# A change to a kernel

A Trainium2 kernel in raw Bass. Each change is traced through the code before it is run; then its result is given, and at the end why.

## The inputs

The reference program's inputs, by name, type and shape:

~~~text
r_dense: float32 [2048, 13]
r_sparse_idx: int32 [2048, 26]
L0_rec_emb_tables: float32 [26, 12500, 64]
L0_rec_dw1: float32 [13, 64]
L0_rec_db1: float32 [64]
L0_rec_dw2: float32 [64, 64]
L0_rec_db2: float32 [64]
L0_rec_ow1: float32 [2079, 512]
L0_rec_ob1: float32 [512]
L0_rec_ow2: float32 [512, 256]
L0_rec_ob2: float32 [256]
L0_rec_ow3: float32 [256, 128]
L0_rec_ob3: float32 [128]
L0_rec_ow4: float32 [128, 1]
L0_rec_ob4: float32 [1]
~~~

## The kernel

This version passes the check below. Lines that stand in the diff are not repeated here, as marked.

~~~python
from contextlib import ExitStack
import numpy as np
import concourse.bass as bass
from concourse import mybir
F32 = mybir.dt.float32
I32 = mybir.dt.int32
U32 = mybir.dt.uint32
# ... lines 8 to 16 stand in the diff
    idx: bass.AP,
    first: bass.AP,
    table: bass.AP,
    dw1: bass.AP,
    dw2: bass.AP,
    ow1: bass.AP,
    ow1_pairs: bass.AP,
    ow2: bass.AP,
    ow3: bass.AP,
    ow4: bass.AP,
    biases: bass.AP,
    ident: bass.AP,
    out: bass.AP,
    V: int,
):
# ... lines 32 to 51 stand in the diff
        def psum(name, shape):
            return ctx.enter_context(nc.psum_tensor(name, shape, F32))
# ... lines 54 to 73 stand in the diff
        dw1_sb = sb("dw1_sb", [ND, D])
        dw2_sb = sb("dw2_sb", [D, D])
        w1_sb = sb("w1_sb", [P, NP, H1])
        w1d_sb = sb("w1d_sb", [D, H1])
        w1p_sb = sb("w1p_sb", [PR, PC, H1])
# ... lines 79 to 136 stand in the diff
            sp.dma_start(ident_sb[:], ident).then_inc(ident_in, 16)
            for n, (a, b) in enumerate(GROUPS):
                sp.dma_start(w1_sb[:, a:b, :], w1_dram[:, a:b, :]).then_inc(w1_in[n], 16)
            sp.dma_start(w1d_sb[:], ow1[0:D, :]).then_inc(w1x_in, 16)
            sp.dma_start(w1p_sb[:], ow1_pairs.rearrange("(c r) n -> r c n", r=PR)).then_inc(w1x_in, 16)
# ... lines 142 to 171 stand in the diff
                else:
# ... lines 173 to 244 stand in the diff
            act.dma_start(bias_sb[:], biases).then_inc(dense_w_in, 16)
            act.dma_start(dense_sb[:], dense_t).then_inc(dense_w_in, 16)
            act.dma_start(dw1_sb[:], dw1).then_inc(dense_w_in, 16)
            act.dma_start(dw2_sb[:], dw2).then_inc(dense_w_in, 16)
            act.wait_ge(dense_w_in, 4 * 16)
            for c in range(B // CHUNK):
                cols = slice(c * CHUNK, (c + 1) * CHUNK)
                act.wait_ge(dense1_done, c + 1)
                nc.scalar.activation(dense_h[:, cols], gram_ps[0:D, c, :], ACT.Relu,
                                     bias=bias_sb[0:D, DB1:DB1 + 1]).then_inc(dense_h_ready, 1)
            for c in range(B // CHUNK):
                cols = slice(c * CHUNK, (c + 1) * CHUNK)
                act.wait_ge(dense2_done, c + 1)
# ... lines 258 to 312 stand in the diff
            for c in range(B // CHUNK):
                nc.tensor.matmul(gram_ps[0:D, c, :], dw1_sb[:], dense_sb[:, c * CHUNK:(c + 1) * CHUNK],
                                 start=True, stop=True).then_inc(dense1_done, 1)
            for c in range(B // CHUNK):
                pe.wait_ge(dense_h_ready, c + 1)
# ... lines 318 to 471 stand in the diff
    for f in range(n):
        for g in range(f + 1, n):
            number[f, g] = len(number)
    order = []
    for s in range(slots):
        for d in range(1, deltas + 1):
            f, g = emb_of_slot[s], emb_of_slot[(s + d) % slots]
            order.append(number[min(f, g), max(f, g)])
    return order
def kernel(**inputs):
    import numpy as _np
    import concourse.bacc as _bacc
    from concourse import mybir as _mybir
    from concourse.bass_utils import run_bass_kernel_spmd as _run
    x = {k.removeprefix("L0_rec_"): _np.asarray(v) for k, v in inputs.items()}
# ... lines 487 to 504 stand in the diff
        "first_dram": _np.stack([base, idx[:, 0]], axis=1),
        "table_dram": x["emb_tables"].reshape(NF * V, D),
        "dw1_dram": x["dw1"],
        "dw2_dram": x["dw2"],
        "ow1_dram": x["ow1"],
        "ow1_pairs_dram": ow1_pairs,
        "ow2_dram": x["ow2"],
        "ow3_dram": x["ow3"],
        "ow4_dram": x["ow4"],
        "biases_dram": biases,
        "ident_dram": _np.eye(P, dtype=_np.float32),
    }
    arrays = {k: _np.ascontiguousarray(v) for k, v in arrays.items()}
    nc = _bacc.Bacc("TRN2", target_bir_lowering=False, num_devices=1)
    args = [nc.dram_tensor(k, a.shape, _mybir.dt.from_np(a.dtype), kind="ExternalInput").ap()
            for k, a in arrays.items()]
    args.append(nc.dram_tensor("out_dram", (B, 1), F32, kind="ExternalOutput").ap())
    kernel_body(nc, *args, V)
    r = _run(nc, [arrays], core_ids=[0])
    return r.results[0]["out_dram"]
~~~

## The check

Each version is built for the chip and then run in the instruction-level simulator with its race detector on. The run must end, and the outputs must be finite and agree with the reference within bounds. A version can fail by a data race, a semaphore race, a deadlock, NaN or inf, wrong values, a read of memory that it has not written, or a refusal by the build. The simulator fills memory that was never written with NaN and refuses most reads of bytes that still belong to an earlier tile.

## Change 1, to the kernel above

~~~diff
--- before.py
+++ after.py
@@ -8,9 +8,9 @@
 ALU = mybir.AluOpType
 ACT = mybir.ActivationFunctionType
 P = 128
-TILES = 2
-GRAM_PARTS = 8
 GROUPS = [(0, 4), (4, 8), (8, 12), (12, 13)]
+HALVES = [(0, 8), (8, 13)]
+BATCH = 4
 def kernel_body(
     nc: bass.Bass,
     dense_t: bass.AP,
@@ -32,20 +32,25 @@
     ND, B = dense_t.shape
     D = dw1.shape[1]
     H1, H2, H3 = ow1.shape[1], ow2.shape[1], ow3.shape[1]
-    N = TILES * P
-    MACROS = B // N
-    NF = idx.shape[2] // TILES
+    TILES = B // P
+    NF = idx.shape[2]
     NP = NF // 2
     SLOTS = NF + 1
     NDELTA = (SLOTS - 1) // 2
+    NPAIR = SLOTS * NDELTA
     QUAD = 32
     PC = 3
-    PR = SLOTS // PC * NDELTA
+    PR = ow1_pairs.shape[0] // PC
     M1, M2 = H1 // P, H2 // P
     CHUNK = 512
-    COLS = TILES * NF
-    BANK_OUTS = [(0, 1), (2, 3)]
-    assert SLOTS % PC == 0 and PR <= P and 2 * D == P and H3 == P and GROUPS[-1][1] == NP
+    RING = 4
+    NG = len(GROUPS)
+    N = BATCH * P
+    BATCHES = TILES // BATCH
+    SETS = P // QUAD
+    HALF = QUAD // 2
+    GCOLS = SETS * SLOTS
+    assert PR * PC >= NPAIR + 1 and PR <= P and 2 * D == P and H3 == P and H1 == CHUNK and GROUPS[-1][1] == NP
     with ExitStack() as ctx:
         def sb(name, shape, dt=F32):
             return ctx.enter_context(nc.sbuf_tensor(name, shape, dt))
@@ -54,20 +59,21 @@
         def sem(name):
             return ctx.enter_context(nc.semaphore(name))
         tr_ps = psum("tr_ps", [P, 2, CHUNK])
-        l1_ps = psum("l1_ps", [P, 2, CHUNK])
-        gram_ps = psum("gram_ps", [P, 2 * TILES, CHUNK])
-        SMALL = 2
-        idx_raw = sb("idx_raw", [P, MACROS, COLS], I32)
-        first_sb = sb("first_sb", [P, 2, COLS], I32)
-        wrap = sb("wrap", [P, MACROS, COLS])
-        idx_f = sb("idx_f", [P, MACROS, COLS])
-        all_rows = sb("all_rows", [P, (MACROS + 1) * COLS], U32)
+        gram_ps = psum("gram_ps", [P, SETS, CHUNK])
+        l1_ps = psum("l1_ps", [P, CHUNK])
+        top_ps = psum("top_ps", [P, CHUNK])
+        first_sb = sb("first_sb", [P, 2, NF], I32)
+        idx_raw = sb("idx_raw", [P, TILES, NF], I32)
+        wrap = sb("wrap", [P, TILES, NF])
+        idx_f = sb("idx_f", [P, TILES, NF])
         rows = sb("rows", [P, TILES, NF], U32)
-        emb = sb("emb", [P, TILES, NP, 2 * D])
-        feat = sb("feat", [P, QUAD, N])
-        gram_b = sb("gram_b", [P, TILES, SLOTS + NDELTA, QUAD])
-        pairs_b = sb("pairs_b", [P, TILES, SLOTS, NDELTA])
-        pairs = sb("pairs", [PR, PC, N])
+        emb = sb("emb", [P, RING, NP, 2 * D])
+        feat = [sb(f"feat{i}", [P, NP, P]) for i in range(2)]
+        slots = [sb(f"slots{i}", [D, QUAD, SETS, QUAD]) for i in range(2)]
+        gram_c = sb("gram_c", [P, QUAD, SLOTS])
+        gram_b = sb("gram_b", [P, SLOTS + NDELTA, QUAD])
+        pairs_b = sb("pairs_b", [P, PC * PR])
+        pairs = sb("pairs", [PR, PC, P])
         dense_sb = sb("dense_sb", [ND, B])
         dense_h = sb("dense_h", [D, B])
         dense_e = sb("dense_e", [D, B])
@@ -79,58 +85,60 @@
         w2_sb = sb("w2_sb", [P, M1, H2])
         w3_sb = sb("w3_sb", [P, M2, H3])
         w4_sb = sb("w4_sb", [P, 1])
-        bias_sb = sb("bias_sb", [P, 10])
+        bias_sb = sb("bias_sb", [P, 6])
         ident_sb = sb("ident_sb", [P, P])
-        h1 = sb("h1", [P, M1, N])
+        h1 = sb("h1", [P, H1])
+        h1t = [sb(f"h1t{i}", [P, M1, N]) for i in range(2)]
         h2 = sb("h2", [P, M2, N])
         h3 = sb("h3", [P, N])
         y = sb("y", [1, B])
-        OB1, OB2, OB3 = 0, M1, M1 + M2
-        DB1, DB2, OB4 = OB3 + 1, OB3 + 2, OB3 + 3
+        OB2, OB3, DB1, DB2, OB4 = 0, M2, M2 + 1, M2 + 2, M2 + 3
         first_in = sem("first_in")
         idx_in = sem("idx_in")
-        gather_turn = sem("gather_turn")
-        gram_turn = sem("gram_turn")
         dense_w_in = sem("dense_w_in")
         ident_in = sem("ident_in")
-        w1_in = [sem(f"w1_in{n}") for n in range(len(GROUPS))]
+        w1_in = [sem(f"w1_in{n}") for n in range(NG)]
         w1x_in = sem("w1x_in")
         w234_in = sem("w234_in")
-        gathered = [[sem(f"gathered{t}_{n}") for n in range(NP)] for t in range(TILES)]
+        gathered = [[sem(f"gathered{r}_{n}") for n in range(NG)] for r in range(RING)]
         out_stored = sem("out_stored")
         idx_step = sem("idx_step")
-        rows_done = sem("rows_done")
         rows_in = sem("rows_in")
-        zeros_in = sem("zeros_in")
-        gram_turned = sem("gram_turned")
-        dve_evac = sem("dve_evac")
-        h1_dve = sem("h1_dve")
-        h2_dve = sem("h2_dve")
-        h3_ready = sem("h3_ready")
+        consts_in = sem("consts_in")
+        dense1_done = sem("dense1_done")
+        dense2_done = sem("dense2_done")
         dense_h_ready = sem("dense_h_ready")
         dense_e_ready = sem("dense_e_ready")
-        dense_in = sem("dense_in")
-        act_evac = sem("act_evac")
+        transposed = sem("transposed")
+        feat_act = sem("feat_act")
+        feat_dve = sem("feat_dve")
+        dense_slot = sem("dense_slot")
+        slots_act = sem("slots_act")
+        slots_dve = sem("slots_dve")
+        gram_done = sem("gram_done")
+        gram_act = sem("gram_act")
+        gram_dve = sem("gram_dve")
+        gram_turned = sem("gram_turned")
         gram_ext = sem("gram_ext")
         pairs_picked = sem("pairs_picked")
-        h1_act = sem("h1_act")
+        pairs_turned = sem("pairs_turned")
+        pairs_in = sem("pairs_in")
+        l1_done = sem("l1_done")
+        h1_ready = sem("h1_ready")
+        h1_turned = sem("h1_turned")
+        h1t_ready = sem("h1t_ready")
+        l2_done = sem("l2_done")
         h2_act = sem("h2_act")
+        h2_dve = sem("h2_dve")
+        l3_done = sem("l3_done")
+        h3_ready = sem("h3_ready")
+        l4_done = sem("l4_done")
         y_ready = sem("y_ready")
-        dense1_done = sem("dense1_done")
-        dense2_done = sem("dense2_done")
-        transposed = sem("transposed")
-        gram_done = sem("gram_done")
-        pairs_done = sem("pairs_done")
-        l1_done = sem("l1_done")
-        l2_done = sem("l2_done")
-        l3_done = sem("l3_done")
-        l4_done = sem("l4_done")
-        TR_A, TR_B = [1, 2, 3, 4], [5, 6, 7, 8]
-        EV_A, EV_B = [1, 1, 2, 2], [3, 3, 5, 4]
-        EV_PAIRS = [4, 5]
-        TR_N, EV_N = 8, 5
         w1_dram = ow1[D:D + NP * P, :].rearrange("(k p) n -> p k n", p=P)
         block = ctx.enter_context(nc.Block())
+        def closes(t):
+            b, late = divmod(t - BATCH - 1, BATCH)
+            return b if late == 0 and 0 <= b < BATCHES - 1 else None
         @block.sync
         def _(sp):
             sp.dma_start(first_sb[:], first).then_inc(first_in, 16)
@@ -142,30 +150,25 @@
             sp.dma_start(w2_sb[:], ow2.rearrange("(k p) n -> p k n", p=P)).then_inc(w234_in, 16)
             sp.dma_start(w3_sb[:], ow3.rearrange("(k p) n -> p k n", p=P)).then_inc(w234_in, 16)
             sp.dma_start(w4_sb[:], ow4).then_inc(w234_in, 16)
-            sp.wait_ge(y_ready, MACROS)
+            sp.wait_ge(y_ready, BATCHES)
             sp.dma_start(out.rearrange("b o -> o b"), y[:]).then_inc(out_stored, 16)
             sp.wait_ge(out_stored, 16)
         @block.gpsimd
         def _(pool):
-            def gather(t):
-                for k in range(NP):
-                    for e in range(2):
-                        c = 2 * k + e
+            for t in range(TILES):
+                pool.wait_ge(rows_in, min(t, 1) + 1)
+                if t >= 1:
+                    pool.wait_ge(transposed, (t - 1) * NG + 2)
+                for n, (a, b) in enumerate(GROUPS):
+                    for c in range(2 * a, 2 * b):
                         pool.indirect_dma_start(
-                            out=emb[:, t, k, e * D:(e + 1) * D], out_offset=None, in_=table,
+                            out=emb[:, t % RING, c // 2, c % 2 * D:(c % 2 + 1) * D], out_offset=None, in_=table,
                             in_offset=bass.IndirectOffsetOnAxis(ap=rows[:, t, c:c + 1], axis=0),
-                        ).then_inc(gathered[t][k], 16)
-            with pool.Fori(0, MACROS) as m:
-                for t in range(TILES):
-                    pool.wait_ge(rows_in, m * TILES + t + 1)
-                    pool.sem_inc(gather_turn, 1)
-                    gather(t)
+                        ).then_inc(gathered[t % RING][n], 16)
         @block.vector
         def _(dve):
-            def next_rows(m, t):
-                nc.vector.tensor_copy(rows[:, t, :], all_rows[:, bass.ds(m * COLS + t * NF, NF)]).then_inc(rows_in, 1)
             step = 0
-            for a, b in ((0, 1), (1, MACROS)):
+            for a, b in ((0, 1), (1, TILES)):
                 if a == 0:
                     dve.wait_ge(first_in, 16)
                     r = first_sb[:, 1:2, :]
@@ -173,72 +176,80 @@
                     dve.wait_ge(idx_in, 16)
                     r = idx_raw[:, a:b, :]
                 w, f = wrap[:, a:b, :], idx_f[:, a:b, :]
-                base = first_sb[:, 0:1, :].to_broadcast([P, b - a, COLS])
+                base = first_sb[:, 0:1, :].to_broadcast([P, b - a, NF])
                 nc.vector.tensor_scalar(w, r, 0.0, float(V), ALU.is_lt, ALU.mult).then_inc(idx_step, 1)
                 dve.wait_ge(idx_step, step + 1)
                 nc.vector.scalar_tensor_tensor(out=f, in0=r, scalar=float(-V), in1=w,
                                                op0=ALU.max, op1=ALU.add).then_inc(idx_step, 1)
                 dve.wait_ge(idx_step, step + 2)
-                if a == 0:
-                    for t in range(TILES):
-                        cols = slice(t * NF, (t + 1) * NF)
-                        nc.vector.scalar_tensor_tensor(out=rows[:, t, :], in0=f[:, 0, cols], scalar=float(V - 1),
-                                                       in1=base[:, 0, cols], op0=ALU.min,
-                                                       op1=ALU.add).then_inc(rows_in, 1)
-                else:
-                    nc.vector.scalar_tensor_tensor(
-                        out=all_rows[:, a * COLS:b * COLS].rearrange("p (m c) -> p m c", c=COLS), in0=f,
-                        scalar=float(V - 1), in1=base, op0=ALU.min, op1=ALU.add).then_inc(rows_done, 1)
+                nc.vector.scalar_tensor_tensor(out=rows[:, a:b, :], in0=f, scalar=float(V - 1), in1=base,
+                                               op0=ALU.min, op1=ALU.add).then_inc(rows_in, 1)
                 step += 2
-            nc.vector.memset(all_rows[:, MACROS * COLS:], 0).then_inc(rows_done, 1)
-            nc.vector.memset(feat[0:D, SLOTS:QUAD, :], 0.0).then_inc(zeros_in, 1)
-            def evac_features(m, t, n):
+            for i in range(2):
+                nc.vector.memset(slots[i][:, :, :, SLOTS:QUAD], 0.0).then_inc(consts_in, 1)
+            nc.vector.memset(pairs_b[:, NPAIR:NPAIR + 1], 1.0).then_inc(consts_in, 1)
+            nc.vector.memset(pairs_b[:, NPAIR + 1:PC * PR], 0.0).then_inc(consts_in, 1)
+            dve.wait_ge(dense_w_in, 4 * 16)
+            def evac_features(t, n):
                 a, b = GROUPS[n]
-                cols = slice(t * P, (t + 1) * P)
                 src = tr_ps[:, n % 2, 0:(b - a) * P].rearrange("p (k c) -> p k c", c=P)
-                dve.wait_ge(transposed, m * TR_N + (TR_A, TR_B)[t][n])
-                nc.vector.tensor_copy(feat[:, a:b, cols], src)
-                nc.vector.tensor_copy(feat[0:D, NP + a:NP + b, cols], src[D:P]).then_inc(dve_evac, 1)
-            def turn_gram(m, t):
-                dve.wait_ge(gram_done, m * TILES + t + 1)
-                src = gram_ps[:, 2 * t:2 * t + 2, :].rearrange("p k (j g) -> p g (k j)", g=QUAD)[:, 0:SLOTS, :]
-                nc.vector.transpose(gram_b[:, t, 0:SLOTS, :], src).then_inc(gram_turned, 1)
-            def hidden2(m):
-                dve.wait_ge(l2_done, (m + 1) * M2)
-                nc.vector.tensor_scalar(h2[:, 1, :], gram_ps[:, SMALL + 1, 0:N], bias_sb[:, OB2 + 1:OB2 + 2], 0.0,
+                dve.wait_ge(transposed, t * NG + n + 1)
+                if n == NG - 1 and t >= 1:
+                    dve.wait_ge(pairs_turned, t)
+                nc.vector.tensor_copy(feat[t % 2][:, a:b, :], src).then_inc(feat_dve, 1)
+            def odd_slots(t, h):
+                a, b = HALVES[h]
+                src = feat[t % 2][D:P, a:b, :].rearrange("p k (c i) -> p i c k", i=QUAD)
+                dve.wait_ge(feat_act, 2 * t + h + 1)
+                dve.wait_ge(feat_dve, 2 * t + h + 1)
+                nc.vector.tensor_copy(slots[t % 2][:, :, :, NP + a:NP + b], src).then_inc(slots_dve, 1)
+            def pairs_copy(t):
+                dve.wait_ge(pairs_turned, t + 1)
+                nc.vector.tensor_copy(pairs[:], tr_ps[0:PR, 1, P:P + PC * P].rearrange(
+                    "p (c b) -> p c b", b=P)).then_inc(pairs_in, 1)
+            def hidden1_turn(t):
+                dve.wait_ge(h1_turned, t + 1)
+                c = t % BATCH * P
+                nc.vector.tensor_copy(h1t[t // BATCH % 2][:, :, c:c + P],
+                                      top_ps[:].rearrange("p (m b) -> p m b", b=P)).then_inc(h1t_ready, 1)
+            def gram_copies(t, half):
+                dve.wait_ge(gram_done, 2 * t + half + 1)
+                for q in (2, 3):
+                    src = gram_ps[q * QUAD:(q + 1) * QUAD, :, q * SLOTS:q * SLOTS + (SETS - 1) * GCOLS + SLOTS]
+                    src = bass.AP(tensor=src.tensor, offset=src.offset,
+                                  ap=[src.ap[0], [CHUNK, SETS], [GCOLS, SETS], [1, SLOTS]])
+                    last = nc.vector.tensor_copy(
+                        gram_c[q * QUAD:(q + 1) * QUAD, half * HALF:(half + 1) * HALF, :].rearrange(
+                            "p (k r) g -> p k r g", r=SETS), src)
+                last.then_inc(gram_dve, 1)
+            def turn_gram(t):
+                dve.wait_ge(gram_act, 2 * t + 2)
+                dve.wait_ge(gram_dve, 2 * t + 2)
+                nc.vector.transpose(gram_b[:, 0:SLOTS, :],
+                                    gram_c[:].rearrange("p i g -> p g i")).then_inc(gram_turned, 1)
+            def hidden2(b):
+                dve.wait_ge(l2_done, b * M2 + 2)
+                nc.vector.tensor_scalar(h2[:, 1, :], top_ps[:], bias_sb[:, OB2 + 1:OB2 + 2], 0.0,
                                         ALU.add, ALU.max).then_inc(h2_dve, 1)
-            def hidden3(m):
-                dve.wait_ge(l3_done, m + 1)
-                nc.vector.tensor_scalar(h3[:], gram_ps[:, SMALL, 0:N], bias_sb[:, OB3:OB3 + 1], 0.0,
-                                        ALU.add, ALU.max).then_inc(h3_ready, 1)
-            def body(m, before):
-                evac_features(m, 0, 1)
-                if before is not None:
-                    hidden2(before)
-                evac_features(m, 0, 3)
-                if before is not None:
-                    hidden3(before)
-                next_rows(m + 1, 0)
-                turn_gram(m, 0)
-                evac_features(m, 1, 1)
-                evac_features(m, 1, 3)
-                next_rows(m + 1, 1)
-                turn_gram(m, 1)
-                dve.wait_ge(pairs_done, m * TILES + 2)
-                nc.vector.tensor_copy(pairs[:, :, P:2 * P],
-                                      tr_ps[0:PR, 1, 0:PC * P].rearrange("p (c b) -> p c b", b=P)).then_inc(dve_evac, 1)
-                dve.wait_ge(l1_done, m * 2 + 2)
-                for j in (2, 3):
-                    last = nc.vector.tensor_scalar(h1[:, j, :], l1_ps[:, 1, (j - 2) * N:(j - 1) * N],
-                                                   bias_sb[:, OB1 + j:OB1 + j + 1], 0.0, ALU.add, ALU.max)
-                last.then_inc(h1_dve, 1)
-            dve.wait_ge(dense_w_in, 4 * 16)
-            dve.wait_ge(rows_done, 2)
-            body(0, None)
-            with dve.Fori(1, MACROS) as m:
-                body(m, m - 1)
-            hidden2(MACROS - 1)
-            hidden3(MACROS - 1)
+            for t in range(TILES + 2):
+                if t < TILES:
+                    evac_features(t, 1)
+                    odd_slots(t, 0)
+                if t >= 2:
+                    hidden1_turn(t - 2)
+                if t < TILES:
+                    evac_features(t, 3)
+                if 1 <= t <= TILES:
+                    pairs_copy(t - 1)
+                if t < TILES:
+                    odd_slots(t, 1)
+                    gram_copies(t, 0)
+                    gram_copies(t, 1)
+                if closes(t) is not None:
+                    hidden2(closes(t))
+                if t < TILES:
+                    turn_gram(t)
+            hidden2(BATCHES - 1)
         @block.scalar
         def _(act):
             act.dma_start(idx_raw[:], idx).then_inc(idx_in, 16)
@@ -258,55 +269,76 @@
                 nc.scalar.activation(dense_e[:, cols], gram_ps[0:D, c, :], ACT.Relu,
                                      bias=bias_sb[0:D, DB2:DB2 + 1]).then_inc(dense_e_ready, 1)
             act.wait_ge(dense_e_ready, B // CHUNK)
-            def evac_features(m, t, n):
+            def evac_features(t, n):
                 a, b = GROUPS[n]
-                cols = slice(t * P, (t + 1) * P)
                 src = tr_ps[:, n % 2, 0:(b - a) * P].rearrange("p (k c) -> p k c", c=P)
-                act.wait_ge(transposed, m * TR_N + (TR_A, TR_B)[t][n])
-                nc.scalar.copy(feat[:, a:b, cols], src)
-                nc.scalar.copy(feat[0:D, NP + a:NP + b, cols], src[D:P]).then_inc(act_evac, 1)
-            def pick_pairs(m, t):
-                act.wait_ge(gram_turned, m * TILES + t + 1)
-                nc.scalar.copy(gram_b[:, t, SLOTS:SLOTS + NDELTA, SLOTS - NDELTA:SLOTS],
-                               gram_b[:, t, 0:NDELTA, SLOTS - NDELTA:SLOTS]).then_inc(gram_ext, 1)
-                act.wait_ge(gram_ext, m * TILES + t + 1)
-                flat = gram_b[:, t, :, :].rearrange("p g f -> p (g f)")
+                act.wait_ge(transposed, t * NG + n + 1)
+                nc.scalar.copy(feat[t % 2][:, a:b, :], src).then_inc(feat_act, 1)
+            def even_slots(t, h):
+                a, b = HALVES[h]
+                src = feat[t % 2][0:D, a:b, :].rearrange("p k (c i) -> p i c k", i=QUAD)
+                act.wait_ge(feat_act, 2 * t + h + 1)
+                act.wait_ge(feat_dve, 2 * t + h + 1)
+                nc.scalar.copy(slots[t % 2][:, :, :, a:b], src).then_inc(slots_act, 1)
+            def gram_copies(t, half):
+                act.wait_ge(gram_done, 2 * t + half + 1)
+                for q in (0, 1):
+                    src = gram_ps[q * QUAD:(q + 1) * QUAD, :, q * SLOTS:q * SLOTS + (SETS - 1) * GCOLS + SLOTS]
+                    src = bass.AP(tensor=src.tensor, offset=src.offset,
+                                  ap=[src.ap[0], [CHUNK, SETS], [GCOLS, SETS], [1, SLOTS]])
+                    last = nc.scalar.copy(
+                        gram_c[q * QUAD:(q + 1) * QUAD, half * HALF:(half + 1) * HALF, :].rearrange(
+                            "p (k r) g -> p k r g", r=SETS), src)
+                last.then_inc(gram_act, 1)
+            def pick_pairs(t):
+                act.wait_ge(gram_turned, t + 1)
+                nc.scalar.copy(gram_b[:, SLOTS:SLOTS + NDELTA, SLOTS - NDELTA:SLOTS],
+                               gram_b[:, 0:NDELTA, SLOTS - NDELTA:SLOTS]).then_inc(gram_ext, 1)
+                act.wait_ge(gram_ext, t + 1)
+                flat = gram_b[:].rearrange("p g f -> p (g f)")
                 src = bass.AP(tensor=flat.tensor, offset=flat.offset + QUAD,
                               ap=[flat.ap[0], [QUAD + 1, SLOTS], [QUAD, NDELTA]])
-                nc.scalar.copy(pairs_b[:, t, :, :], src).then_inc(pairs_picked, 1)
-            def hidden2(m):
-                act.wait_ge(l2_done, m * M2 + 1)
-                nc.scalar.activation(h2[:, 0, :], gram_ps[:, SMALL, 0:N], ACT.Relu,
+                nc.scalar.copy(pairs_b[:, 0:NPAIR].rearrange("p (s d) -> p s d", d=NDELTA), src).then_inc(
+                    pairs_picked, 1)
+            def hidden1(t):
+                act.wait_ge(l1_done, t + 1)
+                nc.scalar.activation(h1[:], l1_ps[:], ACT.Relu).then_inc(h1_ready, 1)
+            def hidden2(b):
+                act.wait_ge(l2_done, b * M2 + 1)
+                nc.scalar.activation(h2[:, 0, :], top_ps[:], ACT.Relu,
                                      bias=bias_sb[:, OB2:OB2 + 1]).then_inc(h2_act, 1)
-            def result(m):
-                act.wait_ge(l4_done, m + 1)
-                nc.scalar.activation(y[0:1, bass.ds(m * N, N)], gram_ps[0:1, SMALL + 1, 0:N], ACT.Identity,
+            def hidden3(b):
+                act.wait_ge(l3_done, b + 1)
+                nc.scalar.activation(h3[:], top_ps[:], ACT.Relu,
+                                     bias=bias_sb[:, OB3:OB3 + 1]).then_inc(h3_ready, 1)
+            def result(b):
+                act.wait_ge(l4_done, b + 1)
+                nc.scalar.activation(y[0:1, b * N:(b + 1) * N], top_ps[0:1, :], ACT.Identity,
                                      bias=bias_sb[0:1, OB4:OB4 + 1]).then_inc(y_ready, 1)
-            def body(m, before):
-                evac_features(m, 0, 0)
-                nc.scalar.copy(feat[0:D, NF, :], dense_e[:, bass.ds(m * N, N)]).then_inc(dense_in, 1)
-                if before is not None:
-                    hidden2(before)
-                evac_features(m, 0, 2)
-                if before is not None:
-                    result(before)
-                evac_features(m, 1, 0)
-                pick_pairs(m, 0)
-                act.wait_ge(pairs_done, m * TILES + 1)
-                nc.scalar.copy(pairs[:, :, 0:P],
-                               tr_ps[0:PR, 0, 0:PC * P].rearrange("p (c b) -> p c b", b=P)).then_inc(act_evac, 1)
-                evac_features(m, 1, 2)
-                pick_pairs(m, 1)
-                act.wait_ge(l1_done, m * 2 + 1)
-                for j in (0, 1):
-                    last = nc.scalar.activation(h1[:, j, :], l1_ps[:, 0, j * N:(j + 1) * N], ACT.Relu,
-                                                bias=bias_sb[:, OB1 + j:OB1 + j + 1])
-                last.then_inc(h1_act, 1)
-            body(0, None)
-            with act.Fori(1, MACROS) as m:
-                body(m, m - 1)
-            hidden2(MACROS - 1)
-            result(MACROS - 1)
+            for t in range(TILES + 1):
+                if t < TILES:
+                    nc.scalar.copy(slots[t % 2][:, :, :, NF], dense_e[:, t * P:(t + 1) * P].rearrange(
+                        "p (c i) -> p i c", i=QUAD)).then_inc(dense_slot, 1)
+                    evac_features(t, 0)
+                    even_slots(t, 0)
+                if closes(t - 1) is not None:
+                    result(closes(t - 1))
+                if t < TILES:
+                    evac_features(t, 2)
+                    even_slots(t, 1)
+                    gram_copies(t, 0)
+                if closes(t) is not None:
+                    hidden2(closes(t))
+                if t < TILES:
+                    gram_copies(t, 1)
+                    pick_pairs(t)
+                if closes(t) is not None:
+                    hidden3(closes(t))
+                if 1 <= t:
+                    hidden1(t - 1)
+            hidden2(BATCHES - 1)
+            hidden3(BATCHES - 1)
+            result(BATCHES - 1)
         @block.tensor
         def _(pe):
             pe.wait_ge(dense_w_in, 4 * 16)
@@ -318,154 +350,129 @@
                 nc.tensor.matmul(gram_ps[0:D, c, :], dw2_sb[:], dense_h[:, c * CHUNK:(c + 1) * CHUNK],
                                  start=True, stop=True).then_inc(dense2_done, 1)
             pe.wait_ge(ident_in, 16)
-            def transposes(m, t, n):
-                evac = (act_evac, dve_evac)[n % 2]
-                before = {(0, 0): 0, (0, 1): 0, (0, 2): EV_A[0], (0, 3): EV_A[1],
-                          (1, 0): EV_A[2], (1, 1): EV_A[3], (1, 2): EV_PAIRS[0], (1, 3): EV_B[1]}[t, n]
-                pe.wait_ge(evac, m * EV_N + before)
+            pe.wait_ge(consts_in, 4)
+            pe.wait_ge(dense_e_ready, B // CHUNK)
+            def transposes(t, n):
                 a, b = GROUPS[n]
+                if 2 * t + n // 2 > 0:
+                    pe.wait_ge((feat_act, feat_dve)[n % 2], 2 * t + n // 2)
+                if n == 1 and t >= 2:
+                    pe.wait_ge(pairs_in, t - 1)
+                pe.wait_ge(gathered[t % RING][n], (t // RING + 1) * 32 * (b - a))
                 for k in range(a, b):
-                    pe.wait_ge(gathered[t][k], m * 32 + 32)
-                    last = nc.tensor.transpose(tr_ps[:, n % 2, (k - a) * P:(k - a + 1) * P], emb[:, t, k, :],
+                    last = nc.tensor.transpose(tr_ps[:, n % 2, (k - a) * P:(k - a + 1) * P], emb[:, t % RING, k, :],
                                                ident_sb[:])
                 last.then_inc(transposed, 1)
-            def layer1(w, x, outs=range(M1), tiles=range(TILES), first=False, last=False):
-                lo, n = tiles[0] * P, len(tiles) * P
-                for j in outs:
-                    c = j % 2 * N + lo
-                    mm = nc.tensor.matmul(l1_ps[:, j // 2, c:c + n], w[:, j * P:(j + 1) * P], x[:, lo:lo + n],
-                                          start=first and j % 2 == 0, stop=last, skip_group_check=True)
-                    if last and j % 2 == 1:
-                        mm.then_inc(l1_done, 1)
-            def features1(k, outs=range(M1), tiles=range(TILES)):
-                layer1(w1_sb[:, k, :], feat[:, k, :], outs, tiles)
-            def features_in(m, t, n):
-                pe.wait_ge((act_evac, dve_evac)[n % 2], m * EV_N + (EV_A, EV_B)[t][n])
-            def gram_begins():
-                pe.sem_inc(gram_turn, 1)
-            def gram(t, part):
-                n = QUAD // GRAM_PARTS
-                for j in range(part * n, (part + 1) * n):
-                    for q in range(P // QUAD):
-                        s = t * P + q * QUAD + j
-                        c = j % 16 * QUAD
-                        mm = nc.tensor.matmul(gram_ps[q * QUAD:(q + 1) * QUAD, 2 * t + j // 16, c:c + SLOTS],
-                                              feat[0:D, :, s], feat[0:D, 0:SLOTS, s], start=True, stop=True)
-                if part == GRAM_PARTS - 1:
-                    mm.then_inc(gram_done, 1)
-            def turn_pairs(m, t):
-                pe.wait_ge(pairs_picked, m * TILES + t + 1)
-                pe.wait_ge((act_evac, dve_evac)[t], m * EV_N + EV_PAIRS[t] - 1)
-                flat = pairs_b[:, t, :, :].rearrange("p f d -> p (f d)")
+            def turn_pairs(t):
+                pe.wait_ge(pairs_picked, t + 1)
                 for c in range(PC):
-                    mm = nc.tensor.transpose(tr_ps[0:PR, t, c * P:(c + 1) * P], flat[:, c * PR:(c + 1) * PR],
-                                             ident_sb[:])
-                mm.then_inc(pairs_done, 1)
-            def layer2(m, j):
+                    mm = nc.tensor.transpose(tr_ps[0:PR, 1, (c + 1) * P:(c + 2) * P],
+                                             pairs_b[:, c * PR:(c + 1) * PR], ident_sb[:])
+                mm.then_inc(pairs_turned, 1)
+            def gram(t, half):
+                if half == 0:
+                    pe.wait_ge(dense_slot, t + 1)
+                    pe.wait_ge(slots_act, 2 * t + 2)
+                    pe.wait_ge(slots_dve, 2 * t + 2)
+                if 2 * t + half > 0:
+                    pe.wait_ge(gram_act, 2 * t + half)
+                    pe.wait_ge(gram_dve, 2 * t + half)
+                for i in range(half * HALF, (half + 1) * HALF):
+                    k, r = i % HALF // SETS, i % SETS
+                    mm = nc.tensor.matmul(gram_ps[:, k, r * GCOLS:(r + 1) * GCOLS], slots[t % 2][:, i].rearrange("p c f -> p (c f)"),
+                                          slots[t % 2][:, i, :, 0:SLOTS],
+                                          start=True, stop=True)
+                mm.then_inc(gram_done, 1)
+            def layer1_begins(t):
+                if t >= 1:
+                    pe.wait_ge(h1_ready, t)
+                if t == 0:
+                    pe.wait_ge(w1x_in, 32)
+                    for s in w1_in:
+                        pe.wait_ge(s, 16)
+                nc.tensor.matmul(l1_ps[:], dense_e[:, t * P:(t + 1) * P], w1d_sb[:], start=True, stop=False)
+            def layer1(t, ks):
+                pe.wait_ge(feat_act, 2 * t + 2)
+                pe.wait_ge(feat_dve, 2 * t + 2)
+                for k in ks:
+                    nc.tensor.matmul(l1_ps[:], feat[t % 2][:, k, :], w1_sb[:, k, :], start=False, stop=False)
+            def layer1_pairs(t):
+                pe.wait_ge(pairs_in, t + 1)
+                for c in range(PC):
+                    mm = nc.tensor.matmul(l1_ps[:], pairs[:, c, :], w1p_sb[:, c, :], start=False, stop=c == PC - 1)
+                mm.then_inc(l1_done, 1)
+            def turn_hidden1(t):
+                pe.wait_ge(h1_ready, t + 1)
+                if t >= 1:
+                    pe.wait_ge(h1t_ready, t)
+                if t >= BATCH + 2 and (t - 2) % BATCH == 0:
+                    pe.wait_ge(y_ready, t // BATCH)
+                for m in range(M1):
+                    mm = nc.tensor.transpose(top_ps[:, m * P:(m + 1) * P], h1[:, m * P:(m + 1) * P], ident_sb[:])
+                mm.then_inc(h1_turned, 1)
+            def layer2(b, j):
+                if j == 0:
+                    if b == 0:
+                        pe.wait_ge(w234_in, 48)
+                    pe.wait_ge(h1t_ready, (b + 1) * BATCH)
+                else:
+                    pe.wait_ge(h2_act, b + 1)
                 for k in range(M1):
-                    if j == 0 and k in (0, 2):
-                        pe.wait_ge((h1_act, h1_dve)[k // 2], m + 1)
-                    mm = nc.tensor.matmul(gram_ps[:, SMALL + j, 0:N], w2_sb[:, k, j * P:(j + 1) * P], h1[:, k, :],
+                    mm = nc.tensor.matmul(top_ps[:], w2_sb[:, k, j * P:(j + 1) * P], h1t[b % 2][:, k, :],
                                           start=(k == 0), stop=(k == M1 - 1))
                 mm.then_inc(l2_done, 1)
-            def layer3(m):
+            def layer3(b):
+                pe.wait_ge(h2_act, b + 1)
+                pe.wait_ge(h2_dve, b + 1)
                 for k in range(M2):
-                    pe.wait_ge((h2_act, h2_dve)[k], m + 1)
-                    mm = nc.tensor.matmul(gram_ps[:, SMALL, 0:N], w3_sb[:, k, :], h2[:, k, :],
+                    mm = nc.tensor.matmul(top_ps[:], w3_sb[:, k, :], h2[:, k, :],
                                           start=(k == 0), stop=(k == M2 - 1))
                 mm.then_inc(l3_done, 1)
-            def layer4(m):
-                pe.wait_ge(h3_ready, m + 1)
-                nc.tensor.matmul(gram_ps[0:1, SMALL + 1, 0:N], w4_sb[:], h3[:], start=True, stop=True).then_inc(l4_done, 1)
-            def body(m, before):
-                transposes(m, 0, 0)
-                transposes(m, 0, 1)
-                if before is not None:
-                    layer2(before, 0)
-                    layer2(before, 1)
-                pe.wait_ge(h1_act, m)
-                pe.wait_ge(h1_dve, m)
-                pe.wait_ge(dense_in, m + 1)
-                layer1(w1d_sb[:], feat[0:D, NF, :], first=True)
-                features_in(m, 0, 0)
-                for k in (0, 1):
-                    features1(k, tiles=[0])
-                transposes(m, 0, 2)
-                if before is not None:
-                    layer3(before)
-                transposes(m, 0, 3)
-                features1(2, tiles=[0])
-                for n in (1, 2, 3):
-                    features_in(m, 0, n)
-                gram_begins()
-                gram(0, 0)
-                features1(3, BANK_OUTS[0], tiles=[0])
-                gram(0, 1)
-                if before is not None:
-                    layer4(before)
-                gram(0, 2)
-                features1(3, BANK_OUTS[1], tiles=[0])
-                gram(0, 3)
-                features1(4, BANK_OUTS[0], tiles=[0])
-                gram(0, 4)
-                features1(4, BANK_OUTS[1], tiles=[0])
-                gram(0, 5)
-                features1(5, BANK_OUTS[0], tiles=[0])
-                transposes(m, 1, 0)
-                gram(0, 6)
-                features1(5, BANK_OUTS[1], tiles=[0])
-                gram(0, 7)
-                features_in(m, 1, 0)
-                for k in (0, 1):
-                    features1(k, tiles=[1])
-                for k in (6, 7, 8):
-                    features1(k, tiles=[0])
-                transposes(m, 1, 1)
-                for k in (2, 3):
-                    features1(k, tiles=[1])
-                turn_pairs(m, 0)
-                features_in(m, 1, 1)
-                for k in (4, 5, 6):
-                    features1(k, tiles=[1])
-                pe.wait_ge(act_evac, m * EV_N + EV_PAIRS[0])
-                for c in range(PC):
-                    layer1(w1p_sb[:, c, :], pairs[:, c, :], tiles=[0])
-                transposes(m, 1, 2)
-                features1(7, tiles=[1])
-                features1(9, tiles=[0])
-                transposes(m, 1, 3)
-                features_in(m, 1, 2)
-                features1(8, tiles=[1])
-                if before is not None:
-                    pe.wait_ge(y_ready, m)
-                features_in(m, 1, 3)
-                gram_begins()
-                for n in range(GRAM_PARTS):
-                    gram(1, n)
-                    if n < 2:
-                        features1(9, BANK_OUTS[n], tiles=[1])
-                    elif n < 2 + M1:
-                        features1(10, [n - 2])
-                features1(11)
-                features1(12, [0])
-                turn_pairs(m, 1)
-                features1(12, [1, 2, 3])
-                pe.wait_ge(dve_evac, m * EV_N + EV_PAIRS[1])
-                for outs in BANK_OUTS:
-                    for c in range(PC):
-                        layer1(w1p_sb[:, c, :], pairs[:, c, :], outs, [1], last=(c == PC - 1))
-            pe.wait_ge(zeros_in, 1)
-            for s in w1_in:
-                pe.wait_ge(s, 16)
-            pe.wait_ge(w1x_in, 32)
-            pe.wait_ge(w234_in, 48)
-            body(0, None)
-            with pe.Fori(1, MACROS) as m:
-                body(m, m - 1)
-            layer2(MACROS - 1, 0)
-            layer2(MACROS - 1, 1)
-            layer3(MACROS - 1)
-            layer4(MACROS - 1)
+            def layer4(b):
+                pe.wait_ge(h3_ready, b + 1)
+                nc.tensor.matmul(top_ps[0:1, :], w4_sb[:], h3[:], start=True, stop=True).then_inc(l4_done, 1)
+            for t in range(TILES + 1):
+                front, back = t < TILES, t >= 1
+                if front:
+                    transposes(t, 0)
+                    transposes(t, 1)
+                if closes(t - 1) is not None:
+                    layer4(closes(t - 1))
+                if back:
+                    layer1_begins(t - 1)
+                    layer1(t - 1, (0, 1))
+                if front:
+                    transposes(t, 2)
+                if t >= 2:
+                    turn_hidden1(t - 2)
+                if back:
+                    layer1(t - 1, (2, 3))
+                if front:
+                    transposes(t, 3)
+                if back:
+                    turn_pairs(t - 1)
+                    layer1(t - 1, (4,))
+                if front:
+                    gram(t, 0)
+                if closes(t) is not None:
+                    layer2(closes(t), 0)
+                if back:
+                    layer1(t - 1, (5, 6, 7, 8))
+                if front:
+                    gram(t, 1)
+                if closes(t) is not None:
+                    layer2(closes(t), 1)
+                if back:
+                    layer1(t - 1, (9, 10, 11, 12))
+                if closes(t) is not None:
+                    layer3(closes(t))
+                if back:
+                    layer1_pairs(t - 1)
+            turn_hidden1(TILES - 1)
+            layer2(BATCHES - 1, 0)
+            layer2(BATCHES - 1, 1)
+            layer3(BATCHES - 1)
+            layer4(BATCHES - 1)
 def pair_rows(slots, deltas, emb_of_slot):
     n = len(emb_of_slot)
     number = {}
@@ -487,18 +494,19 @@
     NF, V, D = x["emb_tables"].shape
     B = x["r_dense"].shape[0]
     NP, SLOTS = NF // 2, NF + 1
-    macros = B // (TILES * P)
-    idx = x["r_sparse_idx"].reshape(macros, TILES, P, NF).transpose(2, 0, 1, 3).reshape(P, macros, TILES * NF)
+    tiles = B // P
+    idx = x["r_sparse_idx"].reshape(tiles, P, NF).transpose(1, 0, 2)
     emb_of_slot = [2 * k + 1 for k in range(NP)] + [2 * k + 2 for k in range(NP)] + [0]
-    ow1_pairs = x["ow1"][SLOTS * D:][_np.array(pair_rows(SLOTS, NF // 2, emb_of_slot))]
-    biases = _np.zeros((P, 10), _np.float32)
-    biases[:, 0:4] = x["ob1"].reshape(4, P).T
-    biases[:, 4:6] = x["ob2"].reshape(2, P).T
-    biases[:, 6] = x["ob3"]
-    biases[0:D, 7] = x["db1"]
-    biases[0:D, 8] = x["db2"]
-    biases[0, 9] = x["ob4"][0]
-    base = _np.tile(_np.arange(NF, dtype=_np.int32) * V, (P, TILES))
+    ow1_pairs = _np.zeros((3 * 118, x["ow1"].shape[1]), _np.float32)
+    ow1_pairs[0:351] = x["ow1"][SLOTS * D:][_np.array(pair_rows(SLOTS, NF // 2, emb_of_slot))]
+    ow1_pairs[351] = x["ob1"]
+    biases = _np.zeros((P, 6), _np.float32)
+    biases[:, 0:2] = x["ob2"].reshape(2, P).T
+    biases[:, 2] = x["ob3"]
+    biases[0:D, 3] = x["db1"]
+    biases[0:D, 4] = x["db2"]
+    biases[0, 5] = x["ob4"][0]
+    base = _np.tile(_np.arange(NF, dtype=_np.int32) * V, (P, 1))
     arrays = {
         "dense_t_dram": x["r_dense"].T,
         "idx_dram": idx,
~~~

### Trace

1. The hunks, in order.
- Constants: `TILES`, `GRAM_PARTS` go; `HALVES` and `BATCH = 4` come.
- Shapes: `TILES = B // P`, `NPAIR = 351`, `PR = 118`, `RING = 4`, `N = 512`, `GCOLS = 108`.
- PSUM: `tr_ps` 2 banks, `gram_ps` 4, `l1_ps` 1, `top_ps` 1.
- SBUF: `emb` ring of 4, double `feat`, `slots`, `h1t`; new `gram_c`; flat `pairs_b`; row-major `h1`.
- Semaphores: new set; `gathered` per ring slot and group; helper `closes(t)`.
- Pool: unrolled gathers gated by `rows_in`, `transposed`.
- DVE: row arithmetic, four const memsets, evacuations, odd slots, gram copies, transpose, `hidden2`.
- ACT: even slots, gram copies, pair picking, `hidden1/2/3`, `result`.
- PE: gram of four samples at once, layer 1 with samples on output partitions, `turn_hidden1`, layers 2 to 4 on `top_ps`.
- Host: `idx` layout, 354-row `ow1_pairs` with `ob1` at row 351, 6-column biases.

2. Space. The dense stage puts `B // CHUNK` chunks in four banks, so B is at most 2048. PSUM uses 2+4+1+1 = 8 banks. With B = 2048, SBUF comes to about 188,900 bytes per partition, against roughly 208 KiB usable. It fits.

3. Gather. Each group has 2(b-a) DMAs of 16, and PE waits `(t // RING + 1) * 32 * (b - a)`: tile 0 group 0 waits 128, tile 4 waits 256, tile 15 waits 512. Can tile t+4 add to the same semaphore early? Its gather waits `transposed` at (t+3)*4+2, which PE reaches only after tile t's waits. `rows_in` reaches 1 for tile 0 and 2 for the rest. That place holds.

4. Bank 1 of `tr_ps`. Group 3 uses columns 0-127 and the turned pairs use 128-511. Does DVE's read of group 3 meet PE's `turn_pairs(t-1)`? `evac_features(t, 3)` waits `pairs_turned` t, so PE has finished. `transposes(t, 1)` overwrites the whole bank after `pairs_in` t-1 and `feat_dve` 2t; at t=2 these are 1 and 4. At t=16, `turn_pairs(15)` follows `layer1(15, (0,1))`, which waits `feat_dve` 32. Closed.

5. `feat` and `slots`. `even_slots(t,0)` reads k 0-7 after both counters reach 2t+1; the second half waits 2t+2. Overwriting `feat[t%2]` follows `transposed` of tile t, which PE issues after `layer1(t-2)` and after `slots_act`/`slots_dve` of t-2. Per the Trainium skill on TensorE, matmuls complete in program order, so that increment covers the older reads. `slots[t%2]` is rewritten after each writer passed `gram_done` 2(t-2)+2. Columns 27-31 are zeroed, and PE waits `consts_in` 4 = 2+1+1.

6. Gram. For i=5, bank 1, columns 108-215, partition 32c+f, column 108+27c'+g. The copy takes c=c'=q with steps 512, 108, 1 and lands at i=4k+r. ACT reads quadrants 0,1 and DVE quadrants 2,3 of a bank; the skill's PSUM page allows different quadrants together. `gram(t,1)` waits `gram_act` and `gram_dve` 2t+1. The 32x32 transposes give `gram_b[32q+i, g, f]`. The pick reaches row 26+13=39, the last of 40. Is all of `pairs_b` written? 0-350 by ACT, 351 as 1.0, 352-353 as 0. Row 351 of the weights holds `ob1`, so the bias enters once.

7. Single buffers. `gram_c`: ACT rewrites it after `gram_turned` t. `gram_b`: DVE rewrites it after `gram_act` 2t+2, behind `pick_pairs(t-1)`. `pairs_b`: rewritten after `gram_done` of t, behind `turn_pairs(t-1)`. `pairs`: rewritten after `pairs_turned` t, behind `layer1_pairs(t-2)`. `h1`: rewritten after `l1_done`, behind `turn_hidden1`. All close.

8. Progress at iteration 5, where `closes(5)` = 0. PE: gram(5,0), layer2(0,0), gram(5,1), layer2(0,1), layer3(0). ACT: gram_copies(5,0), hidden2(0), gram_copies(5,1), then `pick_pairs(5)`, hidden3(0), hidden1(4). DVE: both gram copies, hidden2(0), turn_gram(5). `layer2(0,1)` waits `h2_act` 1, given before ACT's second gram copy. DVE's `hidden2` waits `l2_done` 2, then turns the gram, which frees `pick_pairs`. No cycle.

9. `top_ps`, one bank shared by the hidden-1 turns and layers 2-4. `layer2(0,0)` waits `h1t_ready` 4, when the latest turn is tile 3. `layer2(0,1)` waits `h2_act` 1, `layer3` waits `h2_dve` 1, `layer4` waits `h3_ready` 1. Each overwrite so far follows its reader.

10. After `layer4(0)` in iteration 6, who holds back the next turn? ACT's `result(0)` reads `top_ps[0:1, :]` and increments `y_ready`. PE then runs `turn_hidden1(t - 2)`, with argument 4. The guard inside is `if t >= BATCH + 2 and (t - 2) % BATCH == 0`. The local t is 4, so 4 >= 6 is false and no `y_ready` wait is emitted. Argument 5 also has none; argument 6 waits `y_ready` 1, two turns late. The same holds at iterations 10 and 14: arguments 8 and 12 give remainders 2 and 2, no wait.

11. Could another wait order it? PE after `layer4(0)`: `layer1_begins(5)` waits `h1_ready` 5, from `hidden1(4)` in ACT's iteration 5, before `result(0)`. `layer1(5, (0,1))` waits `feat_act` 12 and `feat_dve` 12, both old. `transposes(6, 2)` waits `feat_act` 13, from `evac_features(6, 0)`, which ACT issues before `result(0)`; its gather does not depend on ACT's result. `turn_hidden1(4)` waits `h1_ready` 5 and `h1t_ready` 4, both already met. Nothing downstream of `result(0)` is awaited. PE writes `top_ps[:, 0:128]`, partition 0 included, while ACT may read it: same bank, same quadrant, same bytes.

12. Remaining places. The final turn of tile 15 waits `h1t_ready` 15, and the last `result` follows `l4_done`; DVE runs to t=17 and drains it. The host slot order matches fields 2k, 2k+1 and dense. The forecast rests on steps 10 and 11: an unordered ACT read and PE write of `top_ps` after each of the first three batches, which a race detector should report whatever the timing, with no earlier certain failure found.

Verdict before the run: it fails with a data race (chance of passing: 4 in 100).

### Result

The version failed with a data race.

~~~text
PsumBankConflict: PSUM bank conflict (core 0): Activation READ(top_ps) and the earlier PE WRITE(top_ps) both use PSUM bank 7, partitions 0-31, and nothing orders them: the earlier instruction is PE instruction #424 and engine Activation is only synchronized with PE instructions through #413.
Prior Instruction I-2791 :  PE Matmult out=[dt.float32@top_ps_set+384:[[512, 128], [1, 128]]] in=[dt.float32@ident_sb_set:[[128, 128], [1, 128]], dt.float32@h1_set+384:[[512, 128], [1, 128]]] start_tensor_calc=True stop_tensor_calc=True is_transpose=True tile_size=(128, 128) tile_position=(0, 0)  update:S[h1_turned]++1
Current Instruction I-1929 : ACT Activation wait:S[l4_done]>=1 out=[dt.float32@y_set:[[2048, 1], [1, 512]]] in=[dt.float32@top_ps_set:[[512, 1], [1, 512]], dt.float32@bias_sb_set+5:[[6, 1], [1, 1]], 1, 0] func=ActivationFunctionType.Identity  update:S[y_ready]++1
~~~

## Trying a fix

Steps 10 and 11 found this: instruction #424, whose `top_ps_set+384` and `h1_turned` mark the last transpose of `turn_hidden1(4)`, against ACT's `result(0)`, ordered only through #413, `layer4(0)`. The guard must test the tile argument; tiles 4, 8, 12 then await `y_ready` 1, 2, 3.

~~~diff
--- before.py
+++ after.py
@@ -406,5 +406,5 @@
                 if t >= 1:
                     pe.wait_ge(h1t_ready, t)
-                if t >= BATCH + 2 and (t - 2) % BATCH == 0:
+                if t >= BATCH and t % BATCH == 0:
                     pe.wait_ge(y_ready, t // BATCH)
                 for m in range(M1):
~~~

The first turn after each `layer4(b)` now follows `result(b)`, so PE cannot overwrite `top_ps` under ACT's read. The new risk is a deadlock at iteration 6: before `result(0)`, ACT needs only `transposes(6, 0)`, `transposes(6, 1)` and DVE's group 1 evacuation, all of which PE has fed before the wait. Iterations 10 and 14 repeat this. What remains is a value or a late-tile fault that the early stop hid. Chance of passing: 89 in 100.

The patched version passed the check.

The run confirms the repaired guard under the simulator's schedule; the patched version was not run on a chip. It cures the fault: the race at tile 4 is gone and none is reported at 8 and 12. PE gives up the chance to run on past these three turns while ACT still reads. "#413, `layer4(0)`" is a count from the code; the message gives only the number.

## Why change 1 failed

The rule is the message's own: accesses by two engines to one PSUM bank in the same quadrant of 32 partitions need an order between them. Before the change, `layer4` wrote `gram_ps[0:1, SMALL + 1, 0:N]`, and PE passed `pe.wait_ge(y_ready, m)` before `gram(1, n)` wrote that bank again.

A run on a chip could go wrong too: the Trainium skill's PSUM page says that an overlapping TensorE write and ScalarE read in one bank and quadrant raise `PSUM_COLLISION`. A PE write before the read also replaces the layer-4 values.

The trace in hindsight. The forecast before the run was right. Step 10 decided it by evaluating the guard at the loop's real arguments, and step 11 by showing that no other wait orders the pair. Counting agrees: 1 matmul in `layer1_begins(5)`, 2 in `layer1(5, (0, 1))`, 4 transposes of group 2 and 4 of the hidden turn make the message's gap of 11.

One number is off. Step 2 has "about 188,900 bytes per partition"; the printed shapes with B = 2048 add to 189,428, which still fits in 208 KiB.

The message's `y_set:[[2048, 1], [1, 512]]` settles that B is 2048. The patched version's pass bears out, for this check, the places closed in steps 3 to 9. The missing waits for the second and third batches were not reported, since the run stopped at the first; the new guard covers them too.

To carry over. When several stages share one PSUM bank, find the first write issued after the one whose result another engine still reads, and evaluate the waits in front of it at that exact loop argument. A wait that starts two trips later protects nothing before it.
